# A change to a kernel

A Trainium2 kernel in raw Bass. Each change is traced through the code before it is run; then its result is given, and at the end why.

## The inputs

The reference program's inputs, by name, type and shape:

~~~text
x: float32 [2, 32, 512]
ctx_4096: float32 [2, 512, 512]
mask_1x1xSxS2_ff0: float32 [1, 1, 32, 512]
L0_xattn_x1_scale: float32 [1]
L0_xattn_x1_zp: float32 [1]
L0_xattn_x2_scale: float32 [1]
L0_xattn_x2_zp: float32 [1]
L0_attn_w_q: float32 [512, 512]
L0_attn_w_k: float32 [512, 512]
L0_attn_w_v: float32 [512, 512]
L0_attn_w_o: float32 [512, 512]
L0_ffn_router_w: float32 [512, 16]
L0_ffn_router_b: float32 [16]
L0_ffn_router_bias: float32 [16]
L0_ffn_ew1: float32 [16, 512, 128]
L0_ffn_eb1: float32 [16, 128]
L0_ffn_ew2: float32 [16, 512, 128]
L0_ffn_eb2: float32 [16, 128]
L0_ffn_ew3: float32 [16, 128, 512]
L0_ffn_eb3: float32 [16, 512]
L0_ffn_sw1: float32 [512, 256]
L0_ffn_sb1: float32 [256]
L0_ffn_sw2: float32 [512, 256]
L0_ffn_sb2: float32 [256]
L0_ffn_sw3: float32 [256, 512]
L0_ffn_sb3: float32 [512]
L1_xattn_Wq: float32 [4096, 512]
L1_xattn_Wk: float32 [1024, 512]
L1_xattn_Wv: float32 [1024, 512]
L1_xattn_Wo: float32 [512, 4096]
L1_xattn_q_norm_w: float32 [128]
L1_xattn_k_norm_w: float32 [128]
L1_attn_Wq: float32 [512, 512]
L1_attn_bq: float32 [512]
L1_attn_Wk: float32 [512, 512]
L1_attn_bk: float32 [512]
L1_attn_Wv: float32 [512, 512]
L1_attn_bv: float32 [512]
L1_attn_Wo: float32 [512, 512]
L1_attn_bo: float32 [512]
L1_ffn_W: float32 [512, 512]
L1_ffn_b: float32 [512]
L1_ffn_A: float32 [64, 512]
L1_ffn_B: float32 [512, 64]
L1_ffn_gate_w: float32 [4, 512]
L1_ffn_gate_b: float32 [4]
~~~

## The kernel

This version passes the check below. Parts that the changes do not touch are left out, as marked.

~~~python
from contextlib import ExitStack
import numpy as np
import concourse.bass as bass
from concourse import mybir
F32 = mybir.dt.float32
F32R = mybir.dt.float32r
BF16 = mybir.dt.bfloat16
ALU = mybir.AluOpType
ACT = mybir.ActivationFunctionType
AX_X = mybir.AxisListType.X
P = 128
B, S, D = 2, 32, 512
T = B * S
CTX = 512
KC = D // P
NH, DK = 32, 16
DV = DK + 1
HPC = P // DK
E, INTER, GROUPS = 16, 128, 4
H, KVH, HD = 32, 8, 128
GH = H // KVH
LN_EPS = 1e-5
BIG = 1e30
RANKS = (8, 16, 32, 64)
THRESH4 = 4 * float(np.float32(0.001))
MAGIC = 1.5 * 2.0 ** 23
QMID = 128.0
C_ID, C_HM, C_T16, C_T4 = 0, 128, 136, 392
C_QW, C_KW, C_RB, C_RBIAS, C_GB, C_Q = 408, 409, 410, 426, 442, 446
C_N = 450
FB_EB, FB_SB, FB_SB3, FB_N = 0, 2048, 2304, 2816
L_AG, L_BT, L_ROWS, L_QKB, L_N = 0, 272, 784, 1296, 2064
SLOT = 2048
SLOTS = 5
(I_WK, I_WQ, I_WV, I_WO, I_W1A, I_W2A, I_SH, I_W1B, I_W2B, I_W3, I_SW3, I_XQ, I_XO) = (
    0, 1, 2, 3, 4, 6, 8, 9, 11, 13, 17, 18, 26)
ITEMS = 34
FILL = [("start", 4), ("start2", 4), ("start3", 4), ("quant", 4), ("quant2", 8), ("mix", 8), ("ln1", 1), ("heads", 3), ("soft1", 6), ("pv1", 3),
        ("ln2", 9), ("ln2b", 1), ("route", 0), ("ffn1", 2), ("ffn2", 0), ("ffn3", 3), ("ffn4", 2), ("ln3", 5), ("ln3b", 1), ("q0", 5), ("rest", 51), ("last", 4)]
WARM = [("first", 60), ("norm4", 11), ("turn4", 3), ("soft2", 9), ("pv2", 1), ("lo", 3), ("move", 2), ("norm5", 11), ("turn5", 3), ("rank", 2)]
UNITS, TILES = 32, 8
KUNITS = 16
K_FIRST = TILES
FILL_TO = {}
_n = 0
for _name, _k in FILL:
    FILL_TO[_name] = (_n, _n + _k)
    _n += _k
assert _n == 4 * UNITS
SEMS = """
x_in cst_in fb_in rw_in ctx_in0 ctx_in1 raw_in0 raw_in1 raw_in2 raw_in3 raw_in4 raw_in5 raw_in6 raw_in7
raw_in8 raw_in9 raw_in10 raw_in11 raw_in12 raw_in13 raw_in14 raw_in15 raw_in16 raw_in17 mask_in
x_up late_in l1w_in0 l1w_in1 l1w_in2 l1w_in3 l1w_in4 out_done
slot0 slot1 slot2 slot3 slot4 item_used high_done low_done
warm_ready dve_step const_ready scal_ready
var_ready rstd_ready xn_ready xnT_psum xT_ready
# ... lines 57 to 60 left out
qsq_done qms_ready rq_ready qn_ready qnT_psum qTx_ready
kv_unit_done kraw_ready kms_ready kms_eps rk_ready kn_ready kT_psum kT_ready v_ready
sx_done pmax_ready pexp_done pn_ready ptx_psum ptx_ready ox_done otx_ready
lq_done lk_done lv_done lqk_turned lv_turned vt_ones vt_ready qd_ready kd_ready ls_done ls_shift le_done
at_ready lo_done lo_ready of_psum of_ready ly_done
xa_done ge_in ge_done xm_ready xmT_psum xmT_ready f_done fin_ready
""".split()
def build(nc, x_d, cst_d, fb_d, rw_d, ctx_d, kv_d, items_d, mask_d, late_d, l1w_d, out_d):
    with ExitStack() as ctx:
        def sb(name, shape, dt=F32):
            return ctx.enter_context(nc.sbuf_tensor(name, shape, dt))
        s = {name: ctx.enter_context(nc.semaphore(name)) for name in SEMS}
        ring = sb("ring", [P, SLOTS, SLOT])
        with nc.sbuf_tensor("cts", [P, 2, B, SLOT], F32R) as cts, nc.sbuf_tensor("wsp", [P, 2, 2, SLOT], F32R) as wsp:
            pass
        lastw = sb("lastw", [P, 8, SLOT])
        kT = sb("kT", [P, KVH, B, CTX])
        V = sb("V", [P, 2, TILES, 512])
# ... lines 79 to 86 left out
        ksq = sb("ksq", [P, 512])
        kn = sb("kn", [P, 3, 512])
        nmask = kn[:, 2, :]
        sc = sb("sc", [P, 260])
        ps = ctx.enter_context(nc.psum_tensor("ps", [P, 8, 512], F32))
        ctxn = V[:, 1]
        q2 = ring[:, SLOTS - 1, :].bitcast(BF16).rearrange("p (g n) -> p g n", n=512)
        vraw = V[:, 1].rearrange("p t n -> p (t n)")
        kraw = kT.rearrange("p g b n -> p (g b n)")
        hi_lo = {("c", b): (cts[:, 0, b, :], cts[:, 1, b, :]) for b in range(B)}
        hi_lo |= {("w", p): (wsp[:, p % 2, 0, :], wsp[:, p % 2, 1, :]) for p in range(4)}
        raw = {("c", b): kraw[:, SLOT * (2 + b):SLOT * (3 + b)] for b in range(B)}
        raw |= {("w", p): kraw[:, SLOT * p:SLOT * p + SLOT] for p in range(3)}
        raw["w", 3] = vraw[:, SLOT:2 * SLOT]
        PIECES = [(("c", 0), 0, 512)] + [(("w", 0), 512 * kc, 512) for kc in range(KC)]
        PIECES += [(("c", 0), 512 * c, 512) for c in range(1, 4)]
        PIECES += [(("c", 1), 512 * c, 512) for c in range(4)]
        PIECES += [(("w", p), SLOT // 2 * h, SLOT // 2) for p in (1, 2, 3) for h in range(2)]
        ACT_SPLIT_AFTER = {2: (8, 9, 10, 11), 4: (12, 13), 13: (14, 15), 18: (16,), 21: (17,)}
        DVE_SPLIT_AFTER = {6: (12, 13), 14: (14, 15), 18: (16,), 21: (17,)}
        l1w = [lastw[:, i, :].rearrange("p (k n) -> p k n", k=KC) for i in range(5)]
        otx = lastw[:, 5, :].rearrange("p (h t) -> p h t", t=T)
        late = lastw[:, 6:8, :].rearrange("p a n -> p (a n)")[:, 0:L_N]
        prob, probT = r1[:, 0:512], r1[:, 512:1024]
        hk, hq = r1[:, 512:768], r1[:, 768:1024]
        qTs = r1[:, 1024:1280].rearrange("p (c t) -> p c t", c=KC)
        ots = r1[:, 1280:1536].rearrange("p (c t) -> p c t", c=KC)
        kbd = r2[:, 0:2048].rearrange("p (b c h k) -> p b c h k", b=B, c=KC, h=HPC)
        vbd = r2[:, 2048:3072].rearrange("p (g e) -> p g e", e=64)
# ... lines 116 to 132 left out
        heads_out = r1[:, 0:256]
        lv = kn[:, 0, 0:256]
        vt = kn[:, 1:3, :].rearrange("p a n -> p (a n)")[:, 0:32 * 25].rearrange("p (d t) -> p d t", t=32)
        lp, at = r2[:, 2048:2560], r2[:, 2560:3072]
        of = lastw[:, 5, 0:256].rearrange("p (i t) -> p i t", i=4)
        xm, xmT = lastw[0:T, 5, 256:320], lastw[0:T, 5, 320:384]
        SBANKS = (6, 0, 1)
# ... lines 140 to 160 left out
        pairs2 = r2[:, 256:512].rearrange("p (i j) -> p i j", j=16)
        def bank(n):
            return ps[:, n, :]
        def halves(n, lo=0, w=256):
            return [ps[T * h:T * h + T, n, lo:lo + w] for h in range(2)]
        def slot(i):
            return ring[:, i % SLOTS, :]
        def key_of(u):
            return u - K_FIRST if 0 <= u - K_FIRST < KUNITS else None
        def value_of(u):
            return None if key_of(u) is not None else u if u < K_FIRST else u - KUNITS
        def turned(n):
            return key_of(n // 4 - 3) if n % 4 == 1 else None
        def ended(n0, n1):
            return [u for u in range(UNITS) if n0 <= 4 * u + 3 < n1]
        def kms_q(m):
            return sc[:, 112 + 4 * m:116 + 4 * m]
        def side(x3, h, t0=0, t1=S):
            return x3[T * h:T * h + T, t0:t1].rearrange("p t (n i) -> p t n i", i=2)
        def wait_low(eng, i):
            eng.wait_ge(s["low_done"], i + 1)
        block = ctx.enter_context(nc.Block())
        @block.sync
        def _(sp):
            def load_item(i):
                if i >= SLOTS:
                    sp.wait_ge(s["item_used"], i - SLOTS + 1)
                if i == SLOTS - 1:
                    sp.wait_ge(s["mix_done"], 1)
                sp.dma_start(slot(i), items_d[i]).then_inc(s[f"slot{i % SLOTS}"], 16)
            def load_raw(i):
                key, lo, n = PIECES[i]
                if key == ("w", 2):
                    wait_low(sp, 11)
                if key == ("w", 3):
                    sp.wait_ge(s["q2_ready"], B)
                sp.dma_start(raw[key][:, lo:lo + n], kv_d[key[1] + 2 * (key[0] == "w")][:, lo:lo + n])\
                  .then_inc(s[f"raw_in{i}"], 16)
            for i in range(8):
                load_raw(i)
            sp.dma_start(x[:, :], x_d).then_inc(s["x_in"], 16)
# ... lines 202 to 226 left out
            for g in range(4):
                sp.dma_start(nmask[S * g:S * g + S, :], mask_d).then_inc(s["mask_in"], 16)
            sp.wait_ge(s["kv_unit_done"], UNITS)
            for i in range(5):
                sp.dma_start(lastw[:, i, :], l1w_d[i]).then_inc(s[f"l1w_in{i}"], 16)
            sp.dma_start(late, late_d).then_inc(s["late_in"], 16)
            for i in range(ITEMS - 8 + SLOTS, ITEMS):
                load_item(i)
            sp.wait_ge(s["fin_ready"], 1)
            sp.dma_start(out_d[:, 0:256], xw[0:T, 0:256]).then_inc(s["out_done"], 16)
            sp.wait_ge(s["out_done"], 32)
        @block.tensor
        def _(pe):
            def fill(name):
                n0, n1 = FILL_TO[name]
                for n in range(n0, n1):
                    u, kc = n // 4, n % 4
                    part, tile = u // TILES, u % TILES
                    b, c = tile // 4, tile % 4
                    if kc == 0 and u >= 2:
                        if key_of(u - 2) is not None:
                            pe.wait_ge(s["kraw_ready"], key_of(u - 2) + 1)
                        else:
                            pe.wait_ge(s["v_ready"], value_of(u - 2) + 1)
                    if u == 0:
                        wait_low(pe, 1 + kc)
                    if part == 0 and kc == 0 and tile:
                        wait_low(pe, 4 + tile)
                    if kc == 0 and tile == 0 and part:
                        wait_low(pe, 11 + 2 * part)
                    hi, lo = (v[:, 512 * kc:512 * kc + 512] for v in hi_lo["w", part])
                    chi, clo = (v[:, 512 * c + P * kc:512 * c + P * kc + P] for v in hi_lo["c", b])
                    for q, (a, w) in enumerate(((chi, hi), (chi, lo), (clo, hi))):
                        mm = pe.matmul(bank(u % 2), a, w, start=(kc == 0 and q == 0), stop=(kc == KC - 1 and q == 2))
                    if kc == KC - 1:
                        mm.then_inc(s["kv_unit_done"], 1)
                    ki = turned(n)
                    if ki is not None:
                        pe.wait_ge(s["kn_ready"], ki + 1)
                        if ki >= 1:
                            pe.wait_ge(s["kT_ready"], ki)
                        for j in range(4):
                            mm = pe.transpose(ps[:, 2, P * j:P * j + P], kn[:, ki % 3, P * j:P * j + P], ident)
                        mm.then_inc(s["kT_psum"], 1)
            def warm(name, n, src=None, width=512):
                src = cst[:, 0:256].bitcast(BF16) if src is None else src
                for _ in range(dict(WARM)[name]):
                    pe.matmul(bank(n)[:, 0:width], src[:, 0:P], src[:, 0:width], start=True, stop=True)
            def item(i):
                pe.wait_ge(s[f"slot{i % SLOTS}"], 16 * (i // SLOTS + 1))
            def turn_xn(n):
                pe.wait_ge(s["xn_ready"], n)
                for kc in range(KC):
                    mm = pe.transpose(ps[:, 5, T * kc:T * kc + T], xn[:, P * kc:P * kc + P], ident[0:T, 0:T])
                mm.then_inc(s["xnT_psum"], 1)
            def turn_x2(n):
                pe.wait_ge(s["xn_ready"], n)
                for j in range(2):
                    mm = pe.transpose(ps[:, 5, P * j:P * j + P], xn2[:, P * j:P * j + P], ident)
                mm.then_inc(s["xnT_psum"], 1)
            def project(n, lhs, w, start=True, stop=True):
                for kc in range(KC):
                    for h in range(2):
                        mm = pe.matmul(halves(n)[h], lhs[:, kc, :], w[:, kc, 256 * h:256 * h + 256],
                                       start=(start and kc == 0), stop=(stop and kc == KC - 1), skip_group_check=True)
                return mm
            pe.wait_ge(s["warm_ready"], 1)
            warm("first", 7, kn[:, 0, 0:256].bitcast(BF16), 119)
            fill("start")
            fill("start2")
            fill("start3")
            pe.wait_ge(s["xq_ready"], 1)
            pe.wait_ge(s["const_ready"], 3)
            identb = r1[0:T, 400:432].bitcast(BF16)
            xqTp = ps[:, 5, 0:128].bitcast(BF16).rearrange("p (k t) -> p k t", k=KC)
            for kc in range(KC):
                mm = pe.transpose(xqTp[:, kc, :], xq[:, P * kc:P * kc + P], identb)
            mm.then_inc(s["xqT_psum"], 1)
            fill("quant")
            fill("quant2")
            pe.wait_ge(s["xqT_ready"], 1)
            pe.wait_ge(s["q2_ready"], B)
# ... lines 309 to 313 left out
            mm.then_inc(s["mix_done"], 1)
            fill("mix")
            turn_xn(1)
            fill("ln1")
            pe.wait_ge(s["xT_ready"], 1)
            for i, n in ((I_WK, 7), (I_WQ, 3)):
                item(i)
                project(n, xT, slot(i).rearrange("p (k n) -> p k n", k=KC)).then_inc(s["item_used"], 1)
            def turn_heads(src, ready, n, done):
                pe.wait_ge(s[ready], 1)
                for j in range(2):
                    mm = pe.transpose(ps[:, n, P * j:P * j + P], src[:, P * j:P * j + P], ident)
                mm.then_inc(s[done], 1)
# ... lines 327 to 369 left out
            def expert_in(i, n):
                for a in range(2):
                    item(i + a)
                    w = slot(i + a).rearrange("p (k h n) -> p k h n", k=2, h=2)
                    for k in range(2):
                        for h in range(2):
                            mm = pe.matmul(ps[T * h:T * h + T, n, :], xT[:, 2 * a + k, :], w[:, k, h, :],
                                           start=(a == 0 and k == 0), stop=(a == 1 and k == 1))
                    mm.then_inc(s["item_used"], 1)
# ... lines 379 to 393 left out
            def turn_h(src, n, w):
                pe.wait_ge(s["h_ready"], n)
                if n == 1:
                    pe.wait_ge(s["xT_ready"], 2)
                else:
                    pe.wait_ge(s["hT_ready"], n - 1)
                for j in range(w):
                    mm = pe.transpose(ps[:, 5, P * j:P * j + P], src[:, P * j:P * j + P], ident)
                mm.then_inc(s["hT_psum"], 1)
# ... lines 403 to 440 left out
            def turn_q(m):
                pe.wait_ge(s["qn_ready"], m + 1)
                if m >= 1:
                    pe.wait_ge(s["qTx_ready"], 2 * m)
                for j in range(4):
                    mm = pe.transpose(ps[:, 5, P * j:P * j + P], qn[m % 2][:, P * j:P * j + P], ident)
                mm.then_inc(s["qnT_psum"], 1)
# ... lines 448 to 462 left out
            NU = KVH * B
            pe.wait_ge(s["kT_ready"], KUNITS)
            pe.wait_ge(s["qTx_ready"], 8)
            def out_heads(g):
                i = I_XO + g
                item(i)
                pe.wait_ge(s["otx_ready"], 2 * g + 2)
                w = slot(i).rearrange("p (j n) -> p j n", j=GH)
                for j in range(GH):
                    for h in range(2):
                        mm = pe.matmul(halves(7)[h], otx[:, GH * g + j, :], w[:, j, 256 * h:256 * h + 256],
                                       start=(g == 0 and j == 0), stop=(g == KVH - 1 and j == GH - 1),
                                       skip_group_check=True)
                mm.then_inc(s["item_used"], 1)
            for k in range(NU + 3):
                if k < NU:
# ... lines 479 to 481 left out
                    elif k:
                        pe.wait_ge(s["v_ready"], KUNITS - 2 + k)
                    pe.matmul(bank(SBANKS[k % 3]), qTx[:, g, b, :], kT[:, g, b, :],
                              start=True, stop=True).then_inc(s["sx_done"], 1)
                    if k == 0:
                        fill("last")
# ... lines 488 to 565 left out
            for h in range(2):
                pe.matmul(halves(3)[h], xmT, late[0:T, L_BT + 256 * h:L_BT + 256 * h + 256],
                          start=False, stop=True, skip_group_check=True).then_inc(s["f_done"], 1)
        @block.vector
        def _(dve):
            steps = [0]
            def link(ins):
                steps[0] += 1
                ins.then_inc(s["dve_step"], 1)
                dve.wait_ge(s["dve_step"], steps[0])
            def evac(name):
                for u in ended(*FILL_TO[name]):
                    v = key_of(u - 1)
                    if v is not None:
                        dve.wait_ge(s["rk_ready"], v + 1)
                        for g in range(4):
                            cols = kn[:, v % 3, HD * g:HD * g + HD]
                            ins = dve.tensor_scalar(cols, cols, rk[v % 2][:, g:g + 1], None, ALU.mult)
                        ins.then_inc(s["kn_ready"], 1)
                    for i in DVE_SPLIT_AFTER.get(u, ()):
                        split(i)
            def split(i):
                key, lo, n = PIECES[i]
                dve.wait_ge(s["high_done"], i + 1)
                hi, low = hi_lo[key]
                dve.tensor_tensor(low[:, lo:lo + n], raw[key][:, lo:lo + n], hi[:, lo:lo + n].bitcast(F32),
                                  ALU.subtract).then_inc(s["low_done"], 1)
            def normalise(n):
                link(dve.bn_stats(st6, x[:, :]))
                link(dve.bn_aggr(mv, st6))
                dve.tensor_scalar(ve, mv[:, 1:2], LN_EPS, None, ALU.add).then_inc(s["var_ready"], 1)
                dve.wait_ge(s["rstd_ready"], n + 1)
                ins = dve.tensor_scalar(xn[:, :], x[:, :], mv[:, 0:1], rstd, ALU.subtract, ALU.mult)
                if n:
                    ins.then_inc(s["xn_ready"], 1)
                else:
                    link(ins)
            def centre(n):
                link(dve.bn_stats(st_own, x2))
                dve.tensor_copy(st_other[0:T, :], st_own[T:P, :])
                link(dve.tensor_copy(st_other[T:P, :], st_own[0:T, :]))
                link(dve.bn_aggr(mv2, st12))
                dve.tensor_scalar(ve2, mv2[:, 1:2], LN_EPS, None, ALU.add).then_inc(s["var_ready"], 1)
                dve.tensor_scalar(xn2, x2, mv2[:, 0:1], None, ALU.subtract).then_inc(s["xn_ready"], 1)
                dve.wait_ge(s["rstd_ready"], n + 1)
            def add_both(n):
                link(dve.tensor_tensor(x2, ps[:, n, 0:256], x2, ALU.add))
            def add_halves(n):
                a = dve.tensor_tensor(x[:, 0:256], halves(n)[0], x[:, 0:256], ALU.add)
                link(a)
                link(dve.tensor_tensor(x[:, 256:512], halves(n)[1], x[:, 256:512], ALU.add))
            dve.memset(kn[:, 0, 0:256], 1.0).then_inc(s["warm_ready"], 1)
            dve.memset(nhalf, -0.5).then_inc(s["const_ready"], 1)
            dve.memset(onesb, 1.0).then_inc(s["const_ready"], 1)
            for i in range(8):
                split(i)
            dve.wait_ge(s["cst_in"], 16)
            q = cst[:, C_Q:C_Q + 4]
# ... lines 624 to 629 left out
            link(dve.tensor_tensor(nw, cst[:, C_QW:C_QW + 1], cst[:, C_KW:C_KW + 1], ALU.mult))
            link(dve.tensor_scalar(nw, nw, -1.0 / float(np.sqrt(HD)), None, ALU.mult))
            dve.wait_ge(s["x_in"], 16)
            normalise(0)
            link(dve.tensor_scalar(xn[:, :], xn[:, :], r1s[0:T, :], q[0:T, 1:2], ALU.mult, ALU.add))
            link(dve.tensor_scalar(xn[:, :], xn[:, :], 0.0, 255.0, ALU.max, ALU.min))
            dve.tensor_scalar(xq, xn[:, :], MAGIC, MAGIC + QMID, ALU.add, ALU.subtract).then_inc(s["xq_ready"], 1)
            dve.wait_ge(s["xq_ready"], 1)
            link(dve.tensor_reduce(rsum, xq, AX_X, ALU.add))
            link(dve.scalar_tensor_tensor(row, off1[0:T, :], float(CTX), rsum, ALU.mult, ALU.add))
            link(dve.tensor_scalar(row, row, off2[0:T, :], None, ALU.mult))
            for b in range(B):
                split(8 + 2 * b)
                split(9 + 2 * b)
                dve.wait_ge(s["ctx_aff"], b + 1)
                link(dve.tensor_scalar(ctxn[:, 4 * b:4 * b + 4, :], ctxn[:, 4 * b:4 * b + 4, :], 0.0, 255.0,
                                       ALU.max, ALU.min))
                dve.tensor_scalar(q2[:, 4 * b:4 * b + 4, :], ctxn[:, 4 * b:4 * b + 4, :], MAGIC, MAGIC + QMID,
                                  ALU.add, ALU.subtract).then_inc(s["q2_ready"], 1)
            dve.wait_ge(s["mix_done"], 1)
            link(dve.tensor_scalar(mixt, ps[T:P, 4, :], off1[0:T, :], row, ALU.mult, ALU.add))
            link(dve.tensor_tensor(mixt, ps[0:T, 3, :], mixt, ALU.add))
            link(dve.scalar_tensor_tensor(x[:, :], mixt, sss[0:T, :], x[:, :], ALU.mult, ALU.add))
            normalise(1)
            evac("mix")
            evac("ln1")
            dve.wait_ge(s["item_used"], I_WK + 1)
            dve.tensor_copy(hk, ps[:, 7, 0:256]).then_inc(s["hk_ready"], 1)
            dve.wait_ge(s["hkT_psum"], 1)
            for b in range(B):
# ... lines 660 to 663 left out
                ins.then_inc(s["kbd_ready"], 1)
            evac("heads")
            s3 = bank(7).rearrange("p (g k) -> p g k", k=S)
            e3 = bank(3).rearrange("p (g k) -> p g k", k=S)
            wide = [P, 16, S]
            dve.wait_ge(s["s_done"], 1)
# ... lines 670 to 676 left out
            dve.transpose(probT, prob).then_inc(s["pt_ready"], 1)
            evac("soft1")
            evac("pv1")
            dve.wait_ge(s["item_used"], I_WO + 1)
# ... lines 681 to 686 left out
            dve.wait_ge(s["lg_ready"], 1)
            dve.tensor_reduce(rz[:, 0:1], lg, AX_X, ALU.max, negate=True).then_inc(s["lg_ready"], 1)
            dve.wait_ge(s["re_done"], 1)
            link(dve.reciprocal(rz[:, 2:3], rz[:, 1:2]))
            link(dve.scalar_tensor_tensor(score, re, rz[:, 2:3], cst[:, C_RBIAS:C_RBIAS + E], ALU.mult, ALU.add))
            link(dve.tensor_reduce(gm, score.rearrange("p (g e) -> p g e", g=GROUPS), AX_X, ALU.max))
            def top2(vals, n, tri, keep):
                a, b2 = pairs[:, 0:n, 0:n], pairs2[:, 0:n, 0:n]
                other, own = vals.unsqueeze(1).to_broadcast([P, n, n]), vals.unsqueeze(2).to_broadcast([P, n, n])
                dve.tensor_tensor(a, other, own, ALU.is_gt)
                link(dve.tensor_tensor(b2, other, own, ALU.is_equal))
                link(dve.tensor_tensor(b2, b2, tri, ALU.mult))
                link(dve.tensor_tensor(a, a, b2, ALU.add))
                link(dve.tensor_reduce(keep, a, AX_X, ALU.add))
                link(dve.tensor_scalar(keep, keep, 1.5, None, ALU.is_lt))
# ... lines 702 to 714 left out
            def inner(r):
                eb = fb[:, 1024 * r:1024 * r + 1024]
                dve.wait_ge(s["item_used"], (I_W1A, I_W1B)[r] + 2)
                dve.tensor_tensor(fa, bank(3), eb[:, 0:512], ALU.add).then_inc(s["silu_in"], 1)
            def gated(r):
                eb = fb[:, 1024 * r:1024 * r + 1024]
                dve.wait_ge(s["item_used"], (I_W2A, I_W2B)[r] + 2)
                link(dve.tensor_tensor(bank(4), bank(4), eb[:, 512:1024], ALU.add))
                dve.wait_ge(s["silu_done"], (1, 3)[r])
                if r == 1:
                    dve.wait_ge(s["hT_psum"], 1)
                for j in range(4):
                    ins = dve.scalar_tensor_tensor(fh[:, P * j:P * j + P], fs[:, P * j:P * j + P],
                                                   gsel[:, 4 * r + j:4 * r + j + 1], bank(4)[:, P * j:P * j + P],
                                                   ALU.mult, ALU.mult)
                ins.then_inc(s["h_ready"], 1)
# ... lines 731 to 767 left out
            NU = KVH * B
            def out_copy(u):
                g, b = u // B, u % B
                dve.wait_ge(s["ox_done"], u + 1)
                dve.tensor_copy(otx[:, GH * g:GH * g + GH, S * b:S * b + S],
                                ps[:, 3 + u % 2, 0:P].rearrange("p (h t) -> p h t", h=GH)).then_inc(s["otx_ready"], 1)
            for u in range(NU + 2):
# ... lines 775 to 782 left out
                if u >= 1 and u <= NU:
                    v = u - 1
                    dve.wait_ge(s["pexp_done"], v + 1)
                    link(dve.reciprocal(prc[:, v:v + 1], psm[:, v:v + 1]))
                    dve.tensor_scalar(pb[v % 3], pb[v % 3], prc[:, v:v + 1], None, ALU.mult).then_inc(s["pn_ready"], 1)
                if u >= 4:
                    out_copy(u - 4)
# ... lines 790 to 834 left out
            centre(5)
            before = sc[0:T, 72:80]
            dve.memset(before[:, 0:1], 0.0)
            link(dve.tensor_tensor(x2, x2, rows[:, 256:512], ALU.add))
            dve.wait_ge(s["xa_done"], 1)
            link(dve.scalar_tensor_tensor(gsc, ps[0:T, 4, 64:68], rstd, cst[0:T, C_GB:C_GB + 4], ALU.mult, ALU.add))
            dve.tensor_reduce(rz[0:T, 0:1], gsc, AX_X, ALU.max, negate=True).then_inc(s["ge_in"], 1)
            dve.wait_ge(s["ge_done"], 1)
            top, inv, f = rz[0:T, 1:2], rz[0:T, 2:3], lg[0:T, 0:8]
            dve.tensor_copy(before[:, 1:2], ge[:, 0:1])
            dve.tensor_tensor(before[:, 2:4], ge[:, 0:1].to_broadcast([T, 2]), ge[:, 1:2].to_broadcast([T, 2]), ALU.max)
            link(dve.tensor_reduce(top, ge, AX_X, ALU.max))
            dve.tensor_tensor(before[:, 4:8], before[:, 2:3].to_broadcast([T, 4]), ge[:, 2:3].to_broadcast([T, 4]), ALU.max)
            link(dve.reciprocal(inv, top))
            link(dve.scalar_tensor_tensor(f, before, top, top.to_broadcast([T, 8]), ALU.is_lt, ALU.mult))
            dve.scalar_tensor_tensor(xm.rearrange("p (i j) -> p i j", j=8),
                                     ps[0:T, 4, 0:64].rearrange("p (i j) -> p i j", j=8), inv,
                                     f.unsqueeze(2).to_broadcast([T, 8, 8]), ALU.mult, ALU.mult)\
               .then_inc(s["xm_ready"], 1)
            dve.wait_ge(s["xmT_psum"], 1)
            dve.tensor_copy(xmT, ps[0:T, 2, 0:T]).then_inc(s["xmT_ready"], 1)
            dve.wait_ge(s["f_done"], 2)
            dve.scalar_tensor_tensor(x2, ps[:, 3, 0:256], rstd2, x2, ALU.mult, ALU.add).then_inc(s["fin_ready"], 1)
        @block.scalar
        def _(act):
            def evac(name):
                n0, n1 = FILL_TO[name]
                for n in range(n0, n1):
                    u = n // 4
                    ki = turned(n)
                    if ki is not None:
                        act.wait_ge(s["kT_psum"], ki + 1)
                        g, b, c = 4 * (ki // TILES), ki % TILES // 4, ki % 4
                        act.activation(kT[:, g:g + 4, b, P * c:P * c + P],
                                       bank(2).rearrange("p (g n) -> p g n", g=4), ACT.Copy).then_inc(s["kT_ready"], 1)
                    if n % 4 != 3:
                        continue
                    act.wait_ge(s["kv_unit_done"], u + 1)
                    k = key_of(u)
                    if k is not None:
                        if k >= 3:
                            act.wait_ge(s["kT_psum"], k - 2)
                        act.activation(kn[:, k % 3, :], bank(u % 2), ACT.Copy).then_inc(s["kraw_ready"], 1)
                        act.wait_ge(s["kraw_ready"], k + 1)
                        if k >= 2:
                            act.wait_ge(s["rk_ready"], k - 1)
                        if k:
                            act.wait_ge(s["kms_ready"], k)
                        for g in range(4):
                            head = slice(HD * g, HD * g + HD)
                            ins = act.activation(ksq[:, head], kn[:, k % 3, head], ACT.Square,
                                                 scale=float(HD ** -0.5), accum_out=kms[k % 2][:, g:g + 1])
                        ins.then_inc(s["kms_ready"], 1)
                    else:
                        v = value_of(u)
                        act.activation(V[:, v // TILES, v % TILES, :], bank(u % 2), ACT.Copy)\
                           .then_inc(s["v_ready"], 1)
                    for i in ACT_SPLIT_AFTER.get(u, ()):
                        split(i)
            def split(i):
                key, lo, n = PIECES[i]
                act.wait_ge(s[f"raw_in{i}"], 16)
                if key[0] == "w" and key[1] >= 2:
                    act.wait_ge(s["kv_unit_done"], TILES * (key[1] - 1))
                act.activation(hi_lo[key][0][:, lo:lo + n], raw[key][:, lo:lo + n], ACT.Copy)\
                   .then_inc(s["high_done"], 1)
            def copy_xT(n):
                act.wait_ge(s["xnT_psum"], n)
                act.activation(xT[:, :, :], ps[:, 5, 0:256].rearrange("p (k t) -> p k t", k=KC), ACT.Copy)\
                   .then_inc(s["xT_ready"], 1)
            act.wait_ge(s["const_ready"], 1)
            act.activation(sc[:, 256:257], nhalf[:, 0:1], ACT.Copy)
            for i in range(8):
                split(i)
            def affine(b):
                act.wait_ge(s[f"ctx_in{b}"], 16)
                act.activation(ctxn[:, 4 * b:4 * b + 4, :], ctxn[:, 4 * b:4 * b + 4, :], ACT.Identity,
                               bias=cst[:, C_Q + 3:C_Q + 4], scale=r2s).then_inc(s["ctx_aff"], 1)
            evac("start")
            evac("start2")
            act.wait_ge(s["scal_ready"], 1)
            affine(0)
            evac("start3")
            act.wait_ge(s["xqT_psum"], 1)
            act.activation(xqT, ps[:, 5, 0:128].bitcast(BF16).rearrange("p (k t) -> p k t", k=KC), ACT.Copy)\
               .then_inc(s["xqT_ready"], 1)
            evac("quant")
            affine(1)
            evac("quant2")
            evac("mix")
            copy_xT(1)
            evac("ln1")
            act.wait_ge(s["item_used"], I_WQ + 1)
            act.activation(hq, ps[:, 3, 0:256], ACT.Copy).then_inc(s["hq_ready"], 1)
            act.wait_ge(s["hqT_psum"], 1)
            act.activation(qTs.rearrange("p (h j) t -> p h j t", h=2),
                           ps[:, 5, 0:256].rearrange("p (j h t) -> p h j t", j=2, h=2), ACT.Copy).then_inc(s["qT_sb"], 1)
            act.wait_ge(s["item_used"], I_WV + 1)
            act.wait_ge(s["vbd_zero"], 1)
            for c in range(KC):
                act.activation(vbd[S * c:S * c + S, :, DK * c:DK * c + DK],
                               ps[S * c:S * c + S, 6, 0:256].rearrange("p (g d) -> p g d", d=DK), ACT.Copy)\
                   .then_inc(s["vbd_ready"], 1)
            evac("heads")
            act.wait_ge(s["s_shift"], 1)
            act.activation(bank(3), bank(7), ACT.Exp, scale=0.25).then_inc(s["e_done"], 1)
            evac("soft1")
            act.wait_ge(s["o_done"], 1)
            act.activation(ots, ps[:, 4, 0:256].rearrange("p (c t) -> p c t", c=KC), ACT.Copy).then_inc(s["ot_ready"], 1)
            evac("pv1")
            evac("ln2")
            copy_xT(2)
            evac("ln2b")
            act.wait_ge(s["lg_ready"], 2)
            act.activation(re, lg, ACT.Exp, bias=rz[:, 0:1], accum_out=rz[:, 1:2]).then_inc(s["re_done"], 1)
            def copy_hT(n, dst, w):
                act.wait_ge(s["hT_psum"], n)
                act.activation(dst, ps[:, 5, 0:w], ACT.Copy).then_inc(s["hT_ready"], 1)
            evac("route")
            act.wait_ge(s["silu_in"], 1)
# ... lines 955 to 967 left out
            act.wait_ge(s["gateT_psum"], 1)
            act.activation(gateT, ps[0:E, 7, 256:256 + T], ACT.Copy).then_inc(s["gateT_ready"], 1)
            evac("ln3")
            copy_xT(3)
            evac("ln3b")
            def copy_qT(m):
                act.wait_ge(s["qnT_psum"], m + 1)
                for a in range(2):
                    act.activation(qTx[:, 4 * a + m].rearrange("p b (j t) -> p b j t", j=GH),
                                   bank(5).rearrange("p (j a b t) -> p a b j t", j=GH, a=2, b=B)[:, a], ACT.Copy,
                                   scale=nw).then_inc(s["qTx_ready"], 1)
            for m in range(4):
                act.wait_ge(s["item_used"], I_XQ + 2 * m + 2)
                if m:
                    act.wait_ge(s["qms_ready"], m)
                act.activation(qsq, bank((3, 4, 6, 7)[m]), ACT.Square).then_inc(s["qsq_done"], 1)
                if m:
                    copy_qT(m - 1)
            act.activation(xw[T:P, 0:256], x[:, 256:512], ACT.Copy).then_inc(s["x_up"], 1)
            evac("q0")
            copy_qT(3)
            act.activation(sc[:, 257:258], nhalf[:, 0:1], ACT.Exp)
            evac("rest")
            NU = KVH * B
            for u in range(NU + 2):
# ... lines 993 to 998 left out
                if u >= 2:
                    v = u - 2
                    act.wait_ge(s["ptx_psum"], v + 1)
                    if v >= 2:
                        act.wait_ge(s["ox_done"], v - 1)
                    act.activation(ptb[v % 2], bank((2, 5)[v % 2]), ACT.Copy).then_inc(s["ptx_ready"], 1)
            def copy_xT2(n):
                act.wait_ge(s["xnT_psum"], n)
                act.activation(xT[:, :, :].rearrange("p (h j) t -> p j h t", h=2),
                               ps[:, 5, 0:256].rearrange("p (j h t) -> p j h t", j=2, h=2), ACT.Copy)\
                   .then_inc(s["xT_ready"], 1)
            copy_xT2(4)
            act.wait_ge(s["lqk_turned"], 1)
            act.activation(side(qd, 0)[:, :, :, 1], side(qd, 1)[:, :, :, 0], ACT.Copy).then_inc(s["qd_ready"], 1)
            act.wait_ge(s["lqk_turned"], 2)
            act.activation(side(kd, 0, 0, 16)[:, :, :, 1], side(kd, 1, 0, 16)[:, :, :, 0], ACT.Copy).then_inc(s["kd_ready"], 1)
            act.wait_ge(s["lv_turned"], 1)
            act.activation(vt[0:T, 16:24, 0:16], vt[T:P, 8:16, 0:16], ACT.Copy).then_inc(s["vt_ready"], 1)
            act.activation(vt[T:P, 0:8, 16:32], vt[0:T, 8:16, 16:32], ACT.Copy).then_inc(s["vt_ready"], 1)
            for f in range(2):
                act.wait_ge(s["ls_shift"], f + 1)
# ... lines 1020 to 1031 left out
        def _(pool):
            def evac(name):
                for u in ended(*FILL_TO[name]):
                    k = key_of(u)
                    if k is not None:
                        pool.wait_ge(s["kms_ready"], k + 1)
                        pool.tensor_scalar(kms[k % 2], kms[k % 2], LN_EPS, None, ALU.add).then_inc(s["kms_eps"], 1)
                        pool.wait_ge(s["kms_eps"], k + 1)
                        if k >= 2:
                            pool.wait_ge(s["kn_ready"], k - 1)
                        pool.tensor_tensor(rk[k % 2], kms[k % 2], nhalf, ALU.pow).then_inc(s["rk_ready"], 1)
            def rsqrt_var(n):
                pool.wait_ge(s["var_ready"], n + 1)
                pool.tensor_tensor(rstd, ve, nhalf[0:T, 0:1], ALU.pow).then_inc(s["rstd_ready"], 1)
# ... lines 1046 to 1063 left out
            def rsqrt_both(n):
                pool.wait_ge(s["var_ready"], n + 1)
                pool.tensor_tensor(rstd2, ve2, nhalf[:, 0:1], ALU.pow).then_inc(s["rstd_ready"], 1)
# ... lines 1067 to 1072 left out
def kernel(**inputs):
# ... lines 1074 to 1076 left out
    f32 = np.float32
    def chunks(w, n=P):
        return w.reshape(-1, n, w.shape[1]).transpose(1, 0, 2)
    def rep(v, n=P):
        return np.broadcast_to(v.reshape(1, -1), (n, v.size))
    x_d = i["x"].reshape(T, D)
    ctx = i["ctx_4096"]
    ctx_d = ctx.reshape(B, KC, P, D).transpose(2, 0, 1, 3).reshape(P, B * KC, D)
    tri = lambda n: rep(np.tril(np.ones((n, n), f32), -1))
    cst_d = np.concatenate([
        np.eye(P, dtype=f32), np.kron(np.eye(HPC, dtype=f32), np.ones((DK, 1), f32)), tri(16), tri(4),
        i["L1_xattn_q_norm_w"].reshape(P, 1), i["L1_xattn_k_norm_w"].reshape(P, 1),
        rep(i["L0_ffn_router_b"]), rep(i["L0_ffn_router_bias"]), rep(i["L1_ffn_gate_b"]),
        rep(i["L0_xattn_x1_scale"]), rep(i["L0_xattn_x1_zp"]), rep(i["L0_xattn_x2_scale"]), rep(i["L0_xattn_x2_zp"]),
    ], axis=1)
    wkT, wvT = i["L1_xattn_Wk"].T, i["L1_xattn_Wv"].T
    tiles = [chunks(c.T).reshape(P, KC, 4, P).transpose(0, 2, 1, 3).reshape(P, SLOT) for c in ctx]
    parts = (wvT[:, :512], wkT[:, :512], wkT[:, 512:], wvT[:, 512:])
    kv_d = np.stack(tiles + [chunks(w).reshape(P, SLOT) for w in parts])
    items = [chunks(i[f"L0_attn_w_{n}"].T).reshape(P, SLOT) for n in "kqv"]
    wo = i["L0_attn_w_o"].T.reshape(KC, 2, 4, DK, D).transpose(1, 0, 3, 2, 4)
    items.append(wo.reshape(P, SLOT))
    ein = [i[f"L0_ffn_ew{n}"].reshape(2, 2, 4, 2, 2, P, INTER).transpose(0, 3, 5, 4, 1, 2, 6).reshape(2, 2, P, SLOT)
           for n in (1, 2)]
    shared = np.stack([i[f"L0_ffn_sw{n}"].reshape(KC, P, 2, INTER) for n in (1, 2)])
    items += [*ein[0][0], *ein[1][0], shared.transpose(2, 1, 0, 3, 4).reshape(P, SLOT), *ein[0][1], *ein[1][1]]
    e3 = i["L0_ffn_ew3"].reshape(2, 2, 2, 2, INTER, D)
    items += list(e3.transpose(0, 2, 4, 3, 1, 5).reshape(4, P, SLOT))
    sw3 = np.zeros((P, SLOT), f32)
    sw3[:, 0:1024] = chunks(i["L0_ffn_sw3"]).reshape(P, 1024)
    sw3[0:E, 1024:1536] = i["L0_ffn_eb3"]
    items.append(sw3)
    wq = i["L1_xattn_Wq"].T.reshape(2, 2, P, 2, 4, 512)
    items += list(wq.transpose(4, 0, 2, 1, 3, 5).reshape(8, P, SLOT))
    items += list(i["L1_xattn_Wo"].T.reshape(KVH, GH, HD, D).transpose(0, 2, 1, 3).reshape(KVH, P, SLOT))
    items_d = np.stack(items)
    eb = np.stack([i[f"L0_ffn_eb{n}"].reshape(2, 2, 512) for n in (1, 2)])
    sbs = np.stack([i[f"L0_ffn_sb{n}"].reshape(2, INTER) for n in (1, 2)])
    fb_d = np.concatenate([
        np.repeat(eb.transpose(2, 1, 0, 3).reshape(2, 2048), T, axis=0),
        np.repeat(sbs.transpose(1, 0, 2).reshape(2, 256), T, axis=0), rep(i["L0_ffn_sb3"])], axis=1)
    rw_d = chunks(i["L0_ffn_router_w"]).reshape(P, 64)
    mask_d = i["mask_1x1xSxS2_ff0"].reshape(S, CTX)
    by_d = lambda w: w.reshape(2, 16, DK, -1).transpose(2, 1, 0, 3).reshape(D, -1)
    lwo = i["L1_attn_Wo"].T.reshape(2, 16, 4, 4, D).transpose(3, 1, 0, 2, 4).reshape(P, SLOT)
    l1w_d = np.stack([chunks(i["L1_attn_Wq"].T).reshape(P, SLOT), chunks(i["L1_attn_Wk"].T).reshape(P, SLOT),
                      chunks(by_d(i["L1_attn_Wv"]).T).reshape(P, SLOT), lwo, chunks(i["L1_ffn_W"].T).reshape(P, SLOT)])
# ... lines 1124 to 1131 left out
    for name, a in (("x", x_d), ("cst", cst_d), ("fb", fb_d), ("rw", rw_d), ("ctx", ctx_d), ("kv", kv_d),
# ... lines 1133 to 1135 left out
        args.append(nc.dram_tensor(f"in_{name}", a.shape, mybir.dt.from_np(a.dtype), kind="ExternalInput").ap())
    out = nc.dram_tensor("out_latents", (T, D), F32, kind="ExternalOutput").ap()
# ... lines 1138 to 1141 left out
~~~

## The check

Each version is built for the chip and then run in the instruction-level simulator with its race detector on. The run must end, and the outputs must be finite and agree with the reference within bounds. A version can fail by a data race, a semaphore race, a deadlock, NaN or inf, wrong values, a read of memory that it has not written, or a refusal by the build. The simulator fills memory that was never written with NaN and refuses most reads of bytes that still belong to an earlier tile.

## Change 1, to the kernel above

~~~diff
--- before.py
+++ after.py
@@ -35,9 +35,9 @@
 (I_WK, I_WQ, I_WV, I_WO, I_W1A, I_W2A, I_SH, I_W1B, I_W2B, I_W3, I_SW3, I_XQ, I_XO) = (
     0, 1, 2, 3, 4, 6, 8, 9, 11, 13, 17, 18, 26)
 ITEMS = 34
-FILL = [("start", 4), ("start2", 4), ("start3", 4), ("quant", 4), ("quant2", 8), ("mix", 8), ("ln1", 1), ("heads", 3), ("soft1", 6), ("pv1", 3),
-        ("ln2", 9), ("ln2b", 1), ("route", 0), ("ffn1", 2), ("ffn2", 0), ("ffn3", 3), ("ffn4", 2), ("ln3", 5), ("ln3b", 1), ("q0", 5), ("rest", 51), ("last", 4)]
-WARM = [("first", 60), ("norm4", 11), ("turn4", 3), ("soft2", 9), ("pv2", 1), ("lo", 3), ("move", 2), ("norm5", 11), ("turn5", 3), ("rank", 2)]
+FILL = [("start", 4), ("start2", 4), ("start3", 6), ("quant", 4), ("quant2", 10), ("mix", 8), ("ln1", 1), ("heads", 3), ("soft1", 6), ("pv1", 3),
+        ("ln2", 9), ("ln2b", 1), ("route", 0), ("ffn1", 2), ("ffn2", 0), ("ffn3", 3), ("ffn4", 2), ("ln3", 5), ("ln3b", 1), ("q0", 5), ("rest", 47), ("last", 4)]
+WARM = [("first", 48), ("norm4", 11), ("turn4", 3), ("soft2", 9), ("pv2", 1), ("lo", 3), ("move", 2), ("norm5", 11), ("turn5", 3), ("rank", 2)]
 UNITS, TILES = 32, 8
 KUNITS = 16
 K_FIRST = TILES
@@ -98,12 +98,12 @@
         raw = {("c", b): kraw[:, SLOT * (2 + b):SLOT * (3 + b)] for b in range(B)}
         raw |= {("w", p): kraw[:, SLOT * p:SLOT * p + SLOT] for p in range(3)}
         raw["w", 3] = vraw[:, SLOT:2 * SLOT]
-        PIECES = [(("c", 0), 0, 512)] + [(("w", 0), 512 * kc, 512) for kc in range(KC)]
-        PIECES += [(("c", 0), 512 * c, 512) for c in range(1, 4)]
-        PIECES += [(("c", 1), 512 * c, 512) for c in range(4)]
+        PIECES = [((name, 0), 512 * kc, 512) for kc in range(KC) for name in "cw"]
+        PIECES += [(("c", 1), 512 * kc, 512) for kc in range(KC)]
         PIECES += [(("w", p), SLOT // 2 * h, SLOT // 2) for p in (1, 2, 3) for h in range(2)]
-        ACT_SPLIT_AFTER = {2: (8, 9, 10, 11), 4: (12, 13), 13: (14, 15), 18: (16,), 21: (17,)}
-        DVE_SPLIT_AFTER = {6: (12, 13), 14: (14, 15), 18: (16,), 21: (17,)}
+        ACT_LOADS = (1, 3, 5)
+        ACT_SPLIT_AFTER = {4: (13,), 13: (14, 15), 18: (16,), 21: (17,)}
+        DVE_SPLIT_AFTER = {14: (14, 15), 18: (16,), 21: (17,)}
         l1w = [lastw[:, i, :].rearrange("p (k n) -> p k n", k=KC) for i in range(5)]
         otx = lastw[:, 5, :].rearrange("p (h t) -> p h t", t=T)
         late = lastw[:, 6:8, :].rearrange("p a n -> p (a n)")[:, 0:L_N]
@@ -171,8 +171,14 @@
             return None if key_of(u) is not None else u if u < K_FIRST else u - KUNITS
         def turned(n):
             return key_of(n // 4 - 3) if n % 4 == 1 else None
+        def quarter(n):
+            return (n % 4, n // 4) if n < 16 else (n // 4, n % 4)
         def ended(n0, n1):
-            return [u for u in range(UNITS) if n0 <= 4 * u + 3 < n1]
+            return [u for u, kc in (quarter(n) for n in range(n0, n1)) if kc == KC - 1]
+        def unit_bank(u):
+            return bank({2: 2, 3: 6, 4: 7}.get(u, u % 2))
+        def unit_before(u):
+            return {5: 1, 6: 0}.get(u, u - 2) if u > 4 else None
         def kms_q(m):
             return sc[:, 112 + 4 * m:116 + 4 * m]
         def side(x3, h, t0=0, t1=S):
@@ -189,6 +195,8 @@
                     sp.wait_ge(s["mix_done"], 1)
                 sp.dma_start(slot(i), items_d[i]).then_inc(s[f"slot{i % SLOTS}"], 16)
             def load_raw(i):
+                if i in ACT_LOADS:
+                    return
                 key, lo, n = PIECES[i]
                 if key == ("w", 2):
                     wait_low(sp, 11)
@@ -240,24 +248,25 @@
             def fill(name):
                 n0, n1 = FILL_TO[name]
                 for n in range(n0, n1):
-                    u, kc = n // 4, n % 4
+                    u, kc = quarter(n)
                     part, tile = u // TILES, u % TILES
                     b, c = tile // 4, tile % 4
-                    if kc == 0 and u >= 2:
-                        if key_of(u - 2) is not None:
-                            pe.wait_ge(s["kraw_ready"], key_of(u - 2) + 1)
+                    before = unit_before(u)
+                    if kc == 0 and before is not None:
+                        if key_of(before) is not None:
+                            pe.wait_ge(s["kraw_ready"], key_of(before) + 1)
                         else:
-                            pe.wait_ge(s["v_ready"], value_of(u - 2) + 1)
+                            pe.wait_ge(s["v_ready"], value_of(before) + 1)
                     if u == 0:
-                        wait_low(pe, 1 + kc)
-                    if part == 0 and kc == 0 and tile:
-                        wait_low(pe, 4 + tile)
+                        wait_low(pe, 2 * kc + 1)
+                    if u == 4:
+                        wait_low(pe, 8 + kc)
                     if kc == 0 and tile == 0 and part:
                         wait_low(pe, 11 + 2 * part)
                     hi, lo = (v[:, 512 * kc:512 * kc + 512] for v in hi_lo["w", part])
-                    chi, clo = (v[:, 512 * c + P * kc:512 * c + P * kc + P] for v in hi_lo["c", b])
+                    chi, clo = (v[:, 512 * kc + P * c:512 * kc + P * c + P] for v in hi_lo["c", b])
                     for q, (a, w) in enumerate(((chi, hi), (chi, lo), (clo, hi))):
-                        mm = pe.matmul(bank(u % 2), a, w, start=(kc == 0 and q == 0), stop=(kc == KC - 1 and q == 2))
+                        mm = pe.matmul(unit_bank(u), a, w, start=(kc == 0 and q == 0), stop=(kc == KC - 1 and q == 2))
                     if kc == KC - 1:
                         mm.then_inc(s["kv_unit_done"], 1)
                     ki = turned(n)
@@ -268,6 +277,18 @@
                         for j in range(4):
                             mm = pe.transpose(ps[:, 2, P * j:P * j + P], kn[:, ki % 3, P * j:P * j + P], ident)
                         mm.then_inc(s["kT_psum"], 1)
+            def first_products():
+                whi, wlo = (v[:, 0:512] for v in hi_lo["w", 0])
+                chi, clo = (v[:, 0:512] for v in hi_lo["c", 0])
+                pe.wait_ge(s["high_done"], 2)
+                for c in range(4):
+                    pe.matmul(unit_bank(c), chi[:, P * c:P * c + P], whi, start=True, stop=False)
+                wait_low(pe, 0)
+                for c in range(4):
+                    pe.matmul(unit_bank(c), clo[:, P * c:P * c + P], whi, start=False, stop=False)
+                wait_low(pe, 1)
+                for c in range(4):
+                    pe.matmul(unit_bank(c), chi[:, P * c:P * c + P], wlo, start=False, stop=False)
             def warm(name, n, src=None, width=512):
                 src = cst[:, 0:256].bitcast(BF16) if src is None else src
                 for _ in range(dict(WARM)[name]):
@@ -291,8 +312,8 @@
                                        start=(start and kc == 0), stop=(stop and kc == KC - 1), skip_group_check=True)
                 return mm
             pe.wait_ge(s["warm_ready"], 1)
-            warm("first", 7, kn[:, 0, 0:256].bitcast(BF16), 119)
-            fill("start")
+            warm("first", 7, kn[:, 0, 0:256].bitcast(BF16), 96)
+            first_products()
             fill("start2")
             fill("start3")
             pe.wait_ge(s["xq_ready"], 1)
@@ -638,14 +659,15 @@
             link(dve.tensor_reduce(rsum, xq, AX_X, ALU.add))
             link(dve.scalar_tensor_tensor(row, off1[0:T, :], float(CTX), rsum, ALU.mult, ALU.add))
             link(dve.tensor_scalar(row, row, off2[0:T, :], None, ALU.mult))
+            for i in range(8, 12):
+                split(i)
             for b in range(B):
-                split(8 + 2 * b)
-                split(9 + 2 * b)
                 dve.wait_ge(s["ctx_aff"], b + 1)
                 link(dve.tensor_scalar(ctxn[:, 4 * b:4 * b + 4, :], ctxn[:, 4 * b:4 * b + 4, :], 0.0, 255.0,
                                        ALU.max, ALU.min))
                 dve.tensor_scalar(q2[:, 4 * b:4 * b + 4, :], ctxn[:, 4 * b:4 * b + 4, :], MAGIC, MAGIC + QMID,
                                   ALU.add, ALU.subtract).then_inc(s["q2_ready"], 1)
+                split(12 + b)
             dve.wait_ge(s["mix_done"], 1)
             link(dve.tensor_scalar(mixt, ps[T:P, 4, :], off1[0:T, :], row, ALU.mult, ALU.add))
             link(dve.tensor_tensor(mixt, ps[0:T, 3, :], mixt, ALU.add))
@@ -860,21 +882,21 @@
             def evac(name):
                 n0, n1 = FILL_TO[name]
                 for n in range(n0, n1):
-                    u = n // 4
+                    u, kc = quarter(n)
                     ki = turned(n)
                     if ki is not None:
                         act.wait_ge(s["kT_psum"], ki + 1)
                         g, b, c = 4 * (ki // TILES), ki % TILES // 4, ki % 4
                         act.activation(kT[:, g:g + 4, b, P * c:P * c + P],
                                        bank(2).rearrange("p (g n) -> p g n", g=4), ACT.Copy).then_inc(s["kT_ready"], 1)
-                    if n % 4 != 3:
+                    if kc != KC - 1:
                         continue
                     act.wait_ge(s["kv_unit_done"], u + 1)
                     k = key_of(u)
                     if k is not None:
                         if k >= 3:
                             act.wait_ge(s["kT_psum"], k - 2)
-                        act.activation(kn[:, k % 3, :], bank(u % 2), ACT.Copy).then_inc(s["kraw_ready"], 1)
+                        act.activation(kn[:, k % 3, :], unit_bank(u), ACT.Copy).then_inc(s["kraw_ready"], 1)
                         act.wait_ge(s["kraw_ready"], k + 1)
                         if k >= 2:
                             act.wait_ge(s["rk_ready"], k - 1)
@@ -887,7 +909,7 @@
                         ins.then_inc(s["kms_ready"], 1)
                     else:
                         v = value_of(u)
-                        act.activation(V[:, v // TILES, v % TILES, :], bank(u % 2), ACT.Copy)\
+                        act.activation(V[:, v // TILES, v % TILES, :], unit_bank(u), ACT.Copy)\
                            .then_inc(s["v_ready"], 1)
                     for i in ACT_SPLIT_AFTER.get(u, ()):
                         split(i)
@@ -902,6 +924,10 @@
                 act.wait_ge(s["xnT_psum"], n)
                 act.activation(xT[:, :, :], ps[:, 5, 0:256].rearrange("p (k t) -> p k t", k=KC), ACT.Copy)\
                    .then_inc(s["xT_ready"], 1)
+            for i in ACT_LOADS:
+                key, lo, n = PIECES[i]
+                act.dma_start(raw[key][:, lo:lo + n], kv_d[key[1] + 2 * (key[0] == "w")][:, lo:lo + n])\
+                   .then_inc(s[f"raw_in{i}"], 16)
             act.wait_ge(s["const_ready"], 1)
             act.activation(sc[:, 256:257], nhalf[:, 0:1], ACT.Copy)
             for i in range(8):
@@ -910,15 +936,16 @@
                 act.wait_ge(s[f"ctx_in{b}"], 16)
                 act.activation(ctxn[:, 4 * b:4 * b + 4, :], ctxn[:, 4 * b:4 * b + 4, :], ACT.Identity,
                                bias=cst[:, C_Q + 3:C_Q + 4], scale=r2s).then_inc(s["ctx_aff"], 1)
-            evac("start")
-            evac("start2")
             act.wait_ge(s["scal_ready"], 1)
             affine(0)
+            for i in range(8, 12):
+                split(i)
             evac("start3")
             act.wait_ge(s["xqT_psum"], 1)
             act.activation(xqT, ps[:, 5, 0:128].bitcast(BF16).rearrange("p (k t) -> p k t", k=KC), ACT.Copy)\
                .then_inc(s["xqT_ready"], 1)
             evac("quant")
+            split(12)
             affine(1)
             evac("quant2")
             evac("mix")
@@ -1090,7 +1117,7 @@
         rep(i["L0_xattn_x1_scale"]), rep(i["L0_xattn_x1_zp"]), rep(i["L0_xattn_x2_scale"]), rep(i["L0_xattn_x2_zp"]),
     ], axis=1)
     wkT, wvT = i["L1_xattn_Wk"].T, i["L1_xattn_Wv"].T
-    tiles = [chunks(c.T).reshape(P, KC, 4, P).transpose(0, 2, 1, 3).reshape(P, SLOT) for c in ctx]
+    tiles = [chunks(c.T).reshape(P, SLOT) for c in ctx]
     parts = (wvT[:, :512], wkT[:, :512], wkT[:, 512:], wvT[:, 512:])
     kv_d = np.stack(tiles + [chunks(w).reshape(P, SLOT) for w in parts])
     items = [chunks(i[f"L0_attn_w_{n}"].T).reshape(P, SLOT) for n in "kqv"]
~~~

### Trace

1. The diff in order.
- FILL: "start3" 4→6, "quant2" 8→10, "rest" 51→47. WARM "first" 60→48.
- PIECES alternates c0/w0 by `kc`, then c1 by `kc`. ACT_LOADS moves pieces 1, 3, 5; the split tables change.
- `quarter`, `ended`, `unit_bank` and `unit_before`: order of quarters, banks 2, 6, 7 for units 2, 3, 4.
- Sync skips the ACT pieces. PE fill has new waits on `low_done`, context offsets and banks.
- `first_products` replaces `fill("start")`; warm width 119→96.
- DVE: splits 8 to 11 go before the `b` loop, 12 and 13 inside it.
- ACT: `evac` uses `quarter`/`unit_bank`, new DMAs, splits 8 to 11 and 12 placed explicitly, start evacs gone.
- Host: context tiles lose their transpose.

2. FILL total: +2 +2 −4 keeps 128, so the assertion holds. Ranges: start 0–3, start2 4–7, start3 8–13, quant 14–17, quant2 18–27, mix 28–35, ln1 36, heads 37–39, soft1 40–45, pv1 46–48, ln2 49–57, ln2b 58, ffn1 59–60, ffn3 61–63, ffn4 64–65, ln3 66–70, ln3b 71, q0 72–76, rest 77–123, last 124–127. From mix on, until rest, each stage is exactly four quarters, or one unit, ahead.

3. Layout. `chunks(c.T)` gives column `512*kc + token`. The reader takes `512*kc + P*c` for 128 columns: token tile `c`, contraction chunk `kc`. Piece 0 = c0 columns 0–511 and piece 1 = w0 columns 0–511, which is all of `kc` 0. PIECES has 8 + 4 + 6 = 18 entries, matching `raw_in0`–`raw_in17`. Values agree.

4. `first_products`. `high_done` ≥ 2 covers pieces 0 and 1, split in order by ACT. `wait_low(pe, 0)` is `low_done` ≥ 1, for `clo`; `wait_low(pe, 1)` is ≥ 2, for `wlo`. The three products per unit are those of `fill`, with `start=True` once per bank. Then u=0 waits `2*kc+1`: low ≥ 4, 6, 8 for kc 1, 2, 3, which covers pieces 2/3, 4/5, 6/7. Units 1–3 follow on PE.

5. Do four open groups disturb each other? Banks are 0, 1, 2, 6; the Trainium skill's PSUM page says `first_mm` clears only the output's own bank. Warm writes bank 7, xq transposes bank 5, and the mix results are read from banks 3 and 4. Unit 4 opens bank 7 after the warm matmuls on the same engine. The groups survive.

6. Bank reuse. u=5, bank 1: before=1, `v_ready` ≥ 2. u=6, bank 0: ≥ 1. u=7, bank 1: before=5, ≥ 6, which also covers ACT's reads of units 2, 3, 4 in banks 2, 6, 7. u=8: before=6, ≥ 7. Later bank-7 `project` and bank-2 transposes follow these waits on PE. ACT reads with the same `unit_bank(u)`. `kv_unit_done` rises in order 0, 1, 2, 3, since kc=3 runs n=12–15.

7. u=4: `8 + kc` gives low ≥ 9, 10, 11, 12: pieces 8–11, c1 by `kc`. Units 5–7 follow with all of c1. u=8 needs low ≥ 14, pieces 12 and 13. u=16 at n=64 (ffn4) needs low ≥ 16; DVE splits 14, 15 after unit 14, n=59, in ffn1.

8. Can the early stages lock? ACT: splits 0–7, `scal_ready`, affine(0), 8–11, evac u0 and u1, `xqT_psum`, evac u2 and u3, 12, affine(1), evac u4, 13, u5, u6. DVE: xq, 8–11, `ctx_aff` 1, q2, 12, `ctx_aff` 2, q2, 13, `mix_done`. PE: start3 needs low 8; transposes need `xq_ready`, issued before DVE split 8; quant needs low 10; quant2 needs low 12 and `v_ready` 2, 1. DVE split 12 needs high 13, given before affine(1). Split 13 needs high 14, after `kv_unit_done` 5, which needs only low 12. No cycle among the printed waits.

9. New dependency: the second `q2_ready` now follows split 12, hence `raw_in12`. If sync issued piece 12 behind item 4's `mix_done` wait, this would lock. The order of those loads is in omitted lines (202–226); nothing printed puts piece 12 behind it.

10. Raw buffers. w2 raw lies over c0 raw; its load waits low ≥ 12, all context pieces. w3 raw lies over `ctxn`'s second half and waits `q2_ready` B. w2 high overwrites w0 high after `kv_unit_done` ≥ 8. kT writes for key 0 overlay w0/w1 raw after low ≥ 14. The ACT DMAs write untouched w0 columns, and each split waits its own `raw_in` 16. Issue from the ACT queue is allowed: the DMA page of the Trainium skill lists plain copies from SP/ACT.

11. Keys, shifted by one unit. u=8 (key 0) ends at n=35, in mix, formerly heads. ACT: copies to `kn[:, 0]`, long after warm read it, and squares with no Pool wait. DVE: `ended("heads")` = [9], key 0, waits `rk_ready` 1. First turn n=45 is in soft1: PE waits `kn_ready` 1, given by DVE at heads. ACT copies it in soft1, and key 3 at n=47 waits `kT_psum` 1. Middle: n=57, key 3, needs `kn_ready` 4, from u=12 at n=51, in ln2: the former pattern moved by one unit. Last: n=125 gives key_of(28), None; the final key is 15, at u=26, in rest.

12. Does Pool evacuate "mix"? Its `evac` calculates `rk` for key 0 only if called for the stage holding unit 8. The calls are in omitted lines. DVE and ACT print `evac("mix")` and `evac("ln1")`. Without Pool's, `rk_ready` would lag and the keys would stall; the printed lines do not show this.

13. Does the earlier `ksq`/`kms` write meet the mix temporaries? `ksq` has its own allocation; the places of `mixt` and `kms` are omitted. ACT writes V[:, 0] for units 0–7, apart from `ctxn` in V[:, 1]. This stays open, without evidence of overlap.

14. Weighing: the riskiest new accesses are the units in banks 2, 6 and 7, closed by `v_ready` ≥ 6 at unit 7, and the piece waits, closed by `2 * kc + 1` and `8 + kc`. Every printed order closes. What remains is the omitted Pool call for mix, the place of piece 12's load, and aliasing of `mixt`; a hang would be the first failure among these. The forecast is a pass.

Verdict before the run: it passes the check (chance of passing: 72 in 100).

### Result

The version passed the check. It also gave the right result on a Trainium2 chip.

## Why change 1 passed

A near version deadlocked:

~~~text
DeadlockException: Deadlock detected!
simulate(): machine quiescent with 58 timeline(s) still parked — deadlock:
  core 0 I-1706: parked on SemWait { wait: SyncWait { sync_type: semaphore, id: 138, ant_name: Some("item_used"), wait_mode: sem_ge_imm, wait_value: Some(1), wait_reg: None }, receive_overhead_ns: 7 }
  core 0 I-2228: parked on SemWait { wait: SyncWait { sync_type: semaphore, id: 188, ant_name: Some("kv_unit_done"), wait_mode: sem_ge_imm, wait_value: Some(8), wait_reg: None }, receive_overhead_ns: 8 }
[cut]
~~~

From that version to this one:

~~~diff
--- before.py
+++ after.py
@@ -883,5 +883,5 @@
                 n0, n1 = FILL_TO[name]
                 for n in range(n0, n1):
-                    u = n // 4
+                    u, kc = quarter(n)
                     ki = turned(n)
                     if ki is not None:
@@ -890,5 +890,5 @@
                         act.activation(kT[:, g:g + 4, b, P * c:P * c + P],
                                        bank(2).rearrange("p (g n) -> p g n", g=4), ACT.Copy).then_inc(s["kT_ready"], 1)
-                    if n % 4 != 3:
+                    if kc != KC - 1:
                         continue
                     act.wait_ge(s["kv_unit_done"], u + 1)
~~~

Units 0 to 3 are now interleaved. `quarter(n)` makes them end at n=12 to 15, so start3 (8–13) ends units 0 and 1, and quant (14–17) ends units 2 and 3. The calls `evac("start")` and `evac("start2")` are gone. ACT's `u, kc = quarter(n)` with `if kc != KC - 1` therefore drains units 0 and 1 in start3.

The near version kept `u = n // 4` and `n % 4 != 3` there. Its start3 drains only unit 2 (n=11), quant drains unit 3 (n=15), and quant2 drains units 4, 5 and 6 (n=19, 23, 27). Units 0 and 1 are never drained, and `v_ready` stops at 5. At n=28 PE opens unit 7, whose `unit_before` is 5, and waits for `v_ready` ≥ 6. ACT at n=31 waits for `kv_unit_done` ≥ 8, which only unit 7 can give. That is the message's wait on `kv_unit_done`, value 8, likely ACT's. The wait on `item_used`, value 1, is likely DVE's after `evac("ln1")`: PE never reaches the first projection.

The rule comes from the code: the drainer must follow the producer's order of units and miss none. In this version the sixth `v_ready` comes from unit 5, before unit 7 opens.

The trace in hindsight. Step 8 decided it: it places ACT's drains of units 0 and 1 in start3 and of units 2 and 3 in quant, as `quarter` requires. Step 6 counts `v_ready` ≥ 6 at unit 7, the wait on which the near version's PE must stop. The trace did not ask what the old ACT indexing would do once the two start drains were removed.

Steps 9, 12 and 13 rested on left-out lines. The pass settles them for the checker: piece 12 does not lock behind `mix_done`, Pool supplies `rk_ready` in time, and no harmful overlap with `mixt` was found. The correct chip result agrees for the run made.

To carry over. When a change reorders how a producer finishes its units and removes drain calls, list for each stage the units that the consumer drains, and check the count against the producer's next reuse wait.
